# A change to a kernel

A Trainium2 kernel in raw Bass. Each change is traced through the code before it is run; then its result is given, and at the end why.

## The inputs

From the reference program:

~~~python
kernel_name = 'mk_adaln_ffn_d2_seqx_r8_230b3b'
~~~

The reference program's inputs, by name, type and shape:

~~~text
x: float32 [8, 256, 128]
itok_B_0_2: int32 [8]
itok_B_0_8: int32 [8]
L0_cond_W1: float32 [128, 32]
L0_cond_b1: float32 [32]
L0_cond_v: float32 [32]
L0_ffn_gate_weight: float32 [8, 128]
L0_ffn_w1: float32 [8, 512, 128]
L0_ffn_b1: float32 [8, 512]
L0_ffn_w2: float32 [8, 128, 512]
L0_ffn_b2: float32 [8, 128]
L1_cond_W1: float32 [10, 128, 32]
L1_cond_b1: float32 [10, 32]
L1_cond_W2: float32 [10, 32, 128]
L1_cond_b2: float32 [10, 128]
L1_cond_gamma: float32 [10, 128]
L1_cond_beta: float32 [10, 128]
L1_ffn_gate_w: float32 [128, 8]
L1_ffn_w1: float32 [8, 128, 512]
L1_ffn_b1: float32 [8, 512]
L1_ffn_w2: float32 [8, 512, 128]
L1_ffn_b2: float32 [8, 128]
L1_ffn_gamma: float32 [128]
L1_ffn_beta: float32 [128]
~~~

## The kernel

This version passes the check below. Parts that the changes do not touch are left out, as marked.

~~~python
import numpy as np
import concourse.bass as bass
from concourse import mybir
from contextlib import ExitStack
F32 = mybir.dt.float32
F32R = mybir.dt.float32r
BF16 = mybir.dt.bfloat16
F16 = mybir.dt.float16
I32 = mybir.dt.int32
U32 = mybir.dt.uint32
ACT = mybir.ActivationFunctionType
ALU = mybir.AluOpType
AX = mybir.AxisListType
B, S, D, E, H, A = 8, 256, 128, 8, 512, 32
N = B * S
NT = N // 128
# ... lines 17 to 19 left out
BIG = 1.0e30
EPS = 1e-5
GA = 3
TA = GA * 4
# ... lines 24 to 29 stand in the diff
XP = 256.0
NR = 8
FULL = [(0, 2), (0,)]
AT = {
# ... lines 34 to 75 left out
    "yo": 1.3,
# ... lines 77 to 79 left out
    "weigh": 5.0,
    "moe": 2.2,
}
LAG = 3
NH = 4
NTMP = 3
# ... lines 86 to 92 stand in the diff
    "rank": 12.8, "e": 13.0, "w": 16.6, "x2T": 12.9, "x2a": 13.2, "cT": 20.5, "scatter": 2.0,
}
LATE = {
    "h": 1.5, "act_h": 1.5, "xa": 3.3, "stats": 3.6, "rstd": 4.4, "s1": 5.5, "s2": 7.0, "stats2": 8.5, "rstd2": 9.4,
    "n2": 11.2, "nT": 13.5, "xn": 12.9, "nb": 15.35, "hi": 14.6, "lo": 15.8, "lg": 15.3, "d": 14.5, "top": 14.7,
# ... lines 98 to 100 left out
def step_order():
    out = []
    for p in range(2):
        out += [(0, e, g, e) for g in range(GA) for e in (2 * p, 2 * p + 1)]
# ... lines 105 to 113 left out
def build_adaln_ffn(nc, t, out):
    STEPS = step_order()
    NS0 = 32
    US = 4 * NS0
    UD = US + 2 * NTL
    UNITS = [("dense", s, c) for s in range(NS0) for c in range(4)]
# ... lines 120 to 126 left out
    RES = [("dense", s) for s in range(NS0)] + [("tile", i) for i in range(NTL)] + [("dense", s) for s in range(NS0, NS0 + E)]
    res_of = {x: q for q, x in enumerate(RES)}
    def last_unit(q):
        kind, v = RES[q]
        return unit0(v) + 3 if kind == "dense" else US + 2 * v + 1
    with ExitStack() as ctx:
        def sb(name, shape, dt=F32):
            return ctx.enter_context(nc.sbuf_tensor(name, shape, dt))
        def sem(name):
            return ctx.enter_context(nc.semaphore(name))
        scr = [nc.dram_tensor(f"gates{i}", [NT, E, 128], F32, kind="Internal").ap() for i in range(2)]
# ... lines 138 to 174 left out
        gw1 = sb("gw1", [D, E])
# ... lines 176 to 190 left out
        xh = sb("xh", [128, 2, N // 2], F16)
        xl = sb("xl", [128, 2, N // 2], F16)
# ... lines 193 to 195 left out
        ml = hr[:, B * 128 + S:B * 128 + 2 * S]
        xbh = sb("xbh", [128, 512], F16)
        xbl = sb("xbl", [128, 512], F16)
# ... lines 199 to 207 stand in the diff
        OB = sb("OB", [128, TA, E], BF16)
# ... lines 209 to 221 stand in the diff
        tef = sb("tef", [128, 2, NTL])
# ... lines 223 to 229 stand in the diff
        mo = sb("mo", [128, 2, D])
        whl = sb("whl", [128, 2 * E * 512], F16)
        wh = whl[:, 0:E * 512].rearrange("p (e n) -> p e n", e=E)
        wl = whl[:, E * 512:2 * E * 512].rearrange("p (e n) -> p e n", e=E)
        w2 = sb("w2", [128, E, 512])
        w2s = w2[:, :, :].rearrange("p e n -> p (e n)").bitcast(F16).rearrange("p (e n) -> p e n", e=E)
        yg = whl[:, :].bitcast(F32)[:, 0:2 * TA * D].rearrange("p (k d) -> p k d", d=D)
# ... lines 237 to 241 left out
        fgc = sb("fgc", [D, 2])
# ... lines 243 to 259 left out
        iota8 = sb("iota8", [128, 4, E])
# ... lines 261 to 263 left out
        bank = [ctx.enter_context(nc.psum_tensor(f"bank{i}", [128, 512], F32)) for i in range(8)]
        ld = {}
# ... lines 266 to 273 left out
        s_m2 = sem("s_m2")
# ... lines 275 to 282 left out
        s_w16h = sem("s_w16h")
        s_w16 = sem("s_w16")
        s_w2b = [sem(f"s_w2b{e}") for e in range(E)]
# ... lines 286 to 302 stand in the diff
        t_b2 = sem("t_b2")
        s_ab = sem("s_ab")
        s_raw = [sem(f"s_raw{i}") for i in range(2)]
# ... lines 306 to 308 left out
        s_gtb = [sem(f"s_gtb{i}") for i in range(GA)]
# ... lines 310 to 368 left out
        def at(q, pos, fn):
            Q[q].append((pos, len(Q[q]), fn))
        def spread(q, who, pos, step, parts):
# ... lines 372 to 382 left out
        def is_split(u):
            kind, v, c = UNITS[u]
# ... lines 385 to 390 left out
        def slot_free(eng, u):
            if nsp[u] > NH:
                eng.wait_ge(s_m2, split_units[nsp[u] - 1 - NH] + 1)
# ... lines 394 to 403 left out
        nha = np.cumsum(HIA).tolist()
        nhd = np.cumsum([s and not x for s, x in zip(SPLIT, HIA)]).tolist()
        def after(name, g):
            return PLACE[g].get(name, AT.get(name))
        terms = []
        kept = sorted(range(ND), key=lambda s: (STEPS[s][2], s))
        for s in range(NS0 + E):
            if s >= ND:
                terms.append((unit0(s) + 4 + LAG + AT["term"], "y", s))
            else:
# ... lines 414 to 420 stand in the diff
        for g in range(GA):
            terms.append((WP[4 * g + 3] + AT["moe"] + 0.8, "moe", g))
        terms.sort(key=lambda x: x[0])
# ... lines 424 to 429 left out
        def group_of(kind, v):
            return STEPS[v][2] if kind == "y" else v
# ... lines 432 to 462 left out
        def tpos(i):
            return max(US - 0.4 + 0.05 * i, US + 2 * i - 5 + AT["tile"])
# ... lines 465 to 469 left out
        misc.sort(key=lambda x: x[0])
        HOLD = {"xa": 4.5, "nb": 1.6, "moe": 7.5, "bis": 1.8, "rk": 2.0}
        mb, held = {}, [(-1e9, None), (-1e9 + 1, None)]
# ... lines 473 to 483 left out
        def tile_number(eng, name, i):
            if (name, "ready") not in regs:
                eng.wait_ge(t_te, 1)
# ... lines 487 to 497 left out
        def pe_m1(u):
            kind, v, c = UNITS[u]
            o = bank[u % 4]
            def fn(pe):
                if kind == "tile":
# ... lines 503 to 505 left out
                    if c == 0:
                        pe.wait_ge(t_xl, v + 1)
# ... lines 508 to 540 left out
        def result_read(eng, q):
            kind, v = RES[q]
            if kind == "tile":
                eng.wait_ge(t_yo, v + 1)
# ... lines 545 to 548 left out
        def pe_m2(u):
            kind, v, c = UNITS[u]
            q = res_of[(kind, v)]
            o = bank[4 + q % 2]
            def fn(pe):
# ... lines 554 to 561 left out
                if kind == "tile":
# ... lines 563 to 573 left out
                    last.then_inc(s_m2, 1)
# ... lines 575 to 578 left out
                if layer == 1 and e == 0 and c == 0:
                    pe.wait_ge(s_w2f, E)
                if not SPLIT[u]:
                    j = FULL[layer].index(c)
                    pe.matmul(o[:, :], w2[:, e, j * 128:j * 128 + 128], h32[:, nfull[u] % NH, :], start=(c == 0), stop=(c == 3))\
                        .then_inc(s_m2, 1)
# ... lines 585 to 595 left out
                pe.matmul(o[:, :], w_h, b_, start=False, stop=(c == 3)).then_inc(s_m2, 1)
            return fn
        def act_gelu(u):
            kind, v, c = UNITS[u]
            def fn(act):
# ... lines 601 to 603 left out
                if not SPLIT[u] and nfull[u] >= NH:
                    act.wait_ge(s_m2, full_units[nfull[u] - NH] + 1)
                if kind == "tile":
                    for k in range(2):
                        last = act.activation(bank[u % 4][:, k * TS:k * TS + TS], bank[u % 4][:, k * TS:k * TS + TS],
                                              ACT.Gelu, bias=b1f[1][:, 2 * c + k:2 * c + k + 4 * (E - 1) + 1][:, bass.ds(r, 1)],
                                              scale=1.0 / (WS * XS))
# ... lines 611 to 614 left out
                act.activation(o, bank[u % 4][:, :],
                               ACT.Gelu if layer else ACT.Gelu_apprx_tanh,
                               bias=b1f[layer][:, e * 4 + c:e * 4 + c + 1],
                               scale=1.0 / (WS * XS) if layer else 1.0 / (WS * XP)).then_inc(s_g, 1)
            return fn
        def hi_part(q, u):
            def fn(eng):
                eng.wait_ge(s_g, u + 1)
                slot_free(eng, u)
                dst = h16[:, slot(u), :]
                if q == "act":
                    eng.activation(dst, bank[u % 4][:, :], ACT.Copy, scale=HS).then_inc(s_hia, 1)
                else:
                    eng.tensor_scalar(dst, bank[u % 4][:, :], HS, None, ALU.mult).then_inc(s_hid, 1)
            return fn
        def lo_part(u):
            def fn(dve):
                if HIA[u]:
                    dve.wait_ge(s_hia, nha[u])
                else:
                    dve.wait_ge(s_hid, nhd[u])
                slot_free(dve, u)
                dve.scalar_tensor_tensor(l16[:, slot(u), :], bank[u % 4][:, :], HS, h16[:, slot(u), :],
                                         ALU.mult, ALU.subtract).then_inc(s_lo, 1)
# ... lines 639 to 653 left out
        def keep(s):
            def fn(act):
                act.wait_ge(s_m2, 4 * s + 4)
                act.activation(ysv[:, s, :], bank[4 + s % 2][:, :], ACT.Copy).then_inc(s_ysv, 1)
# ... lines 658 to 660 left out
        def gated(i, v):
            def fn(dve):
# ... lines 663 to 670 left out
                else:
                    q = res_of[("dense", v)]
                    dve.wait_ge(s_m2, last_unit(q) + 1)
# ... lines 674 to 678 left out
        def copied(i, kind, v):
            def fn(act):
                if i >= NTMP:
                    act.wait_ge(s_acc, i - NTMP + 1)
                act.wait_ge(m_x2T, v + 1)
                act.activation(tmp[:, i % NTMP, :], bank[mb[("x2T", v)][0]][:, :], ACT.Copy).then_inc(s_tma, 1)
            return fn
        def add(i, kind, v):
            g = group_of(kind, v)
            def fn(eng):
# ... lines 689 to 694 left out
                eng.tensor_tensor(a, a, tmp[:, i % NTMP, :], ALU.add).then_inc(s_acc, 1)
            return fn
        def add_moe(i, g):
            def fn(dve):
                dve.wait_ge(t_moe, 4 * g + 4)
                dve.wait_ge(s_ab, g + 1)
                dve.wait_ge(s_acc, i)
                a = acc[:, g * 512:g * 512 + 512]
                dve.tensor_tensor(a, a, bank[mb[("moe", g)][0]][:, :], ALU.add).then_inc(s_acc, 1)
            return fn
        def add_b2(g):
            def fn(dve):
                dve.wait_ge(t_b2, g + 1)
                dve.wait_ge(s_acc, max(done0[g], where[("x2", g)] + 1))
                a = acc[:, g * 512:g * 512 + 512]
                dve.tensor_tensor(a, a, bank[mb[("b2", g)][0]][:, :], ALU.add).then_inc(s_ab, 1)
# ... lines 711 to 713 left out
        for i, (pos, kind, v) in enumerate(terms):
# ... lines 715 to 725 left out
        def load_gates(j):
# ... lines 727 to 729 left out
            def fn(sp):
# ... lines 731 to 737 left out
                sp.dma_start(Gs[:, j % NGS, :].rearrange("q (t p) -> q t p", t=4),
                             src.to_broadcast([128, 4, 128])).then_inc(s_G[j % NGS], 16)
# ... lines 740 to 749 left out
        def w_free(k):
            return -50.0 + 2 * k if k < 4 else -20.0 + 6.0 * (k - 4)
# ... lines 752 to 765 left out
            def fn(sp):
                if k >= 2:
                    raw_read(sp, k - 2)
                src = t["w_0"][:, k, :] if k < NL else t["w_1"][:, ORDER16[k - NL], :]
                sp.dma_start(wraw[:, k % 2, :], src).then_inc(s_raw[k % 2], 16)
            return fn
        def scale_w(k):
            def fn(eng):
                eng.wait_ge(s_raw[k % 2], loaded(k))
                raw = wraw[:, k % 2, :]
                if k == 0:
                    eng.activation(raw, raw, ACT.Copy, scale=WS).then_inc(s_ws, 1)
                else:
                    eng.tensor_scalar(raw, raw, WS, None, ALU.mult).then_inc(s_ws, 1)
# ... lines 780 to 783 left out
        def high_w(k):
            raw = wraw[:, k % 2, :]
            w2r, w2h, _ = w2_parts(k)
            def by_act(act):
                act.wait_ge(s_ws, k + 1)
                act.activation(wh[:, k, :], raw[:, 0:512], ACT.Copy)
                act.activation(w2h, w2r, ACT.Copy).then_inc(s_wh, 1)
# ... lines 791 to 795 left out
        def low_w(k):
            raw = wraw[:, k % 2, :]
            w2r, w2h, w2l = w2_parts(k)
            def fn(pool):
                pool.wait_ge(s_wh, k + 1)
                pool.tensor_tensor(wl[:, k, :], raw[:, 0:512], wh[:, k, :], ALU.subtract).then_inc(s_w, 1)
                if NF:
                    pool.tensor_scalar(w2[:, k, 0:NF * 128], raw[:, 512:512 + NF * 128], HS, None, ALU.mult)
                pool.tensor_tensor(w2l, w2r, w2h, ALU.subtract).then_inc(s_wv, 1)
            return fn
        last_kept = max(where[("y", s)] for s in range(ND))
        def w16_high(k):
            e = ORDER16[k - NL]
            def fn(act):
                act.wait_ge(s_raw[k % 2], loaded(k))
                act.wait_ge(*in_tmp(last_kept))
                act.activation(w16[:, e * 2048:e * 2048 + 1024], wraw[:, k % 2, :], ACT.Copy, scale=WS).then_inc(s_w16h, 1)
            return fn
        def w16_low(k):
            e = ORDER16[k - NL]
            def fn(dve):
                dve.wait_ge(s_w16h, k - NL + 1)
                dve.scalar_tensor_tensor(w16[:, e * 2048 + 1024:e * 2048 + 2048], wraw[:, k % 2, :], WS,
                                         w16[:, e * 2048:e * 2048 + 1024], ALU.mult, ALU.subtract).then_inc(s_w16, 1)
            return fn
        for k in range(NL + E):
            if k < NL:
                at("act" if k == 0 else "pool", EX[0] - 0.5 if k == 0 else w_free(k) + 0.1, scale_w(k))
                at("act" if k == 0 else "pool", EX[0] - 0.4 if k == 0 else w_free(k) + 0.2, high_w(k))
                at("pool", w_free(k) + 0.3, low_w(k))
            else:
                at("act", w_pos(k) + AT["w16h"], w16_high(k))
                at("dve", w_pos(k) + AT["w16l"], w16_low(k))
            if k:
                at("sp", -60.0 + k if k < 2 else w_pos(k - 2) + AT["raw"], load_w(k))
        def load_w2b(e):
            def fn(sp):
                if e == 0:
                    sp.wait_ge(s_m2, US)
# ... lines 835 to 847 stand in the diff
            load_sem(f"x{g}")
        load_sem("mask")
        def load_x(eng, g):
# ... lines 851 to 859 left out
        def pool_loads(pool):
            pool.wait_ge(t_zm, 1)
# ... lines 862 to 871 left out
            act.dma_start(identb[:, :], t["identb"]).then_inc(ld["identb"], 16)
            act.dma_start(gw0[:, :], t["gw0"]).then_inc(ld["g0"], 16)
            act.dma_start(b1f[0][:, :], t["b1_0"]).then_inc(ld["g0"], 16)
# ... lines 875 to 881 stand in the diff
                sp.dma_start(b2T[i][:, :], t[f"b2T_{i}"]).then_inc(ld["bias"], 16)
            sp.dma_start(b2f[:, :], t["b2_1"]).then_inc(ld["bias"], 16)
            sp.dma_start(b1f[1][:, :], t["b1_1"]).then_inc(ld["bias"], 16)
            sp.dma_start(gw1[:, :], t["gw1"]).then_inc(ld["gw1"], 16)
            sp.dma_start(fgc[:, :], t["fgc"]).then_inc(ld["fgc"], 16)
# ... lines 887 to 901 stand in the diff
                    sp.wait_ge(m_one, 3)
                r = sp.value_load(lid[0:1, b:b + 1], min_val=0, max_val=LANGS - 1)
                sp.dma_start(cw1[:, b, :], t["cw1"][bass.ds(r, 1), :, :].rearrange("a p c -> p (a c)")).then_inc(ld["lang"], 16)
                sp.dma_start(cb1[:, b:b + 1], t["cb1"][bass.ds(r, 1), :].rearrange("a p -> p a")).then_inc(ld["lang"], 16)
                sp.dma_start(cw2[0:A + 1, b, :], t["cw2"][bass.ds(r, 1), :, :].rearrange("a p c -> p (a c)"))\
                    .then_inc(ld["lang"], 16)
            return fn
        def sp_scales(sp):
            sp.wait_ge(p_no, B)
            for b in range(B):
                r = sp.value_load(lid[0:1, b:b + 1], min_val=0, max_val=LANGS - 1)
                sp.dma_start(gbc[:, b, :], t["gbc"][bass.ds(r, 1), :].to_broadcast([128, 2 * D])).then_inc(ld["lang"], 16)
        def behind(k):
# ... lines 915 to 921 stand in the diff
        EB = [0, 1, 2, 3, 4, 5, 4, 5]
        kinds = {}
        def mask_kind(eng, name, b):
# ... lines 925 to 929 left out
            return bass.ds(kinds[name][b], 1)
# ... lines 931 to 989 left out
            def fn(pe):
                o = misc_bank(pe, ("pt", b))
                pe.wait_ge(p_no, b + 1)
                for j in range(2):
                    last = pe.transpose(o[:, j * 128:j * 128 + 128], ptm[:, b % 2, j * 128:j * 128 + 128], ident[:, :])
                last.then_inc(p_tr, 1)
# ... lines 996 to 1007 left out
        def evac(b):
            def fn(act):
                act.wait_ge(p_tr, b + 1)
                if b >= 2:
                    act.wait_ge(p_lg, b - 1)
                    act.wait_ge(p_x, b - 1)
                act.activation(pT[:, b % 2, :], bank[mb[("pt", b)][0]][:, 0:256], ACT.Copy).then_inc(p_ev, 1)
# ... lines 1015 to 1031 left out
        def xsplit(b):
            def fn(dve):
                dve.wait_ge(p_ev, b + 1)
                o_h = xh[:, b // 4, (b % 4) * S:(b % 4) * S + S]
                o_l = xl[:, b // 4, (b % 4) * S:(b % 4) * S + S]
                src = bank[mb[("pt", b)][0]][:, 0:256]
                link(dve, "dve", dve.tensor_scalar(o_h, src, XP, None, ALU.mult))
                dve.scalar_tensor_tensor(o_l, src, XP, o_h, ALU.mult, ALU.subtract).then_inc(p_x, 1)
            return fn
        def logcopy(b):
            def fn(dve):
                dve.wait_ge(p_lg, b + 1)
                dve.tensor_copy(L32[:, 2 * b * E:2 * b * E + 2 * E], bank[mb[("pl", b)][0]][:, 0:2 * E]).then_inc(p_lc, 1)
# ... lines 1045 to 1055 left out
        def act_prologue(act):
# ... lines 1057 to 1060 left out
            act.activation(attn, bank[0][:, :], ACT.Tanh, bias=b1c[:, :]).then_inc(p_th, 1)
            act.wait_ge(p_off, 1)
            act.wait_ge(p_sc, 2)
            act.activation(rows, bank[6][0:B, 0:S], ACT.Copy).then_inc(p_row, 1)
            act.activation(cl[:, :], bank[6][0:B, 0:S], ACT.Identity, bias=off_t[:, 2:3]).then_inc(p_row, 1)
        def act_exponent(i):
            def fn(act):
# ... lines 1068 to 1070 left out
                for l in range(2):
                    act.activation(ET(i)[:, l * S:l * S + S], bank[EB[i]][:, l * S:l * S + S], ACT.Exp,
                                   bias=scol[:, l * B + i:l * B + i + 1], scale=-1.0).then_inc(p_ex, 1)
# ... lines 1074 to 1081 left out
        def dve_prologue(dve):
# ... lines 1083 to 1087 left out
            dve.tensor_scalar(vz[:, :], vm[:, :], vc[:, 0:1], None, ALU.mult).then_inc(p_v, 1)
# ... lines 1089 to 1096 left out
            dve.wait_ge(t_zm, 2)
# ... lines 1098 to 1105 left out
            dve.tensor_tensor(ml[0:B, :], mrow, mh[0:B, :].bitcast(F32), ALU.subtract).then_inc(p_m, 1)
# ... lines 1107 to 1128 left out
            def fn(pe):
                o = misc_bank(pe, ("bis", r))
                if r == 0:
                    pe.wait_ge(p_one, 1)
                pe.wait_ge(b_cnt, r + 1)
                n = 3 if r > 1 else 1
                pe.matmul(o[:, 0:n], onesb[:, :], cnt3[:, r % 2, 0:n], start=True, stop=True).then_inc(b_sum, 1)
# ... lines 1136 to 1174 left out
        def gates0_ev(act):
            act.wait_ge(b_gt, 1)
            act.activation(gT0[:, :], bank[mb[("gT0", 0)][0]][:, 0:128], ACT.Copy,
                           scale=1.0 / (WS * HS)).then_inc(b_ev, 1)
# ... lines 1179 to 1184 left out
        def mid(g):
            m = M0[g]
            def pe_h(pe):
                o = misc_bank(pe, ("h", g))
                if g == 0:
                    pe.wait_ge(ld["lang"], 16 * 4 * B)
# ... lines 1191 to 1195 left out
            def act_h(act):
                o = bank[mb[("h", g)][0]]
                act.wait_ge(m_h, g + 1)
                if g == 0:
                    act.wait_ge(ld["lang"], 16 * 4 * B)
# ... lines 1201 to 1203 left out
                for i in range(2):
                    b = 2 * g + i
                    act.activation(hTs[0:A, i * S:i * S + S], o[0:A, i * S:i * S + S], ACT.Relu,
                                   bias=cb1[:, b:b + 1]).then_inc(m_hs, 1)
# ... lines 1208 to 1235 left out
                def fn(pool):
                    pool.wait_ge(ready, g + 1)
                    link(pool, "pool", pool.tensor_scalar(rs[:, k, :], mv[:, k, :, 1], EPS, None, ALU.add))
                    pool.tensor_tensor(rs[:, k, :], rs[:, k, :], mhalf[:, :], ALU.pow).then_inc(done, 1)
                return fn
            def dve_s1(dve):
                o = bank[mb[("xa", g)][0]]
                dve.wait_ge(m_mv, g + 1)
                if g == 0:
                    dve.wait_ge(ld["lang"], 16 * 4 * B)
# ... lines 1246 to 1272 left out
            def dve_z(dve):
# ... lines 1274 to 1276 left out
                    dve.wait_ge(m_nT, g)
                for i in range(4):
                    last = dve.tensor_scalar(n2f[:, i * 128:i * 128 + 128], x2[:, i * 128:i * 128 + 128], mv[:, 1, i, 0:1],
# ... lines 1280 to 1286 stand in the diff
                for i in range(4):
                    last = pe.transpose(o[:, i * 128:i * 128 + 128], xn32[:, i * 128:i * 128 + 128], ident[:, :])
# ... lines 1289 to 1299 stand in the diff
                pe.wait_ge(m_x2, g + 1)
                for i in range(4):
                    last = pe.transpose(o[:, i * 128:i * 128 + 128], x2[:, i * 128:i * 128 + 128], ident[:, :])
# ... lines 1303 to 1309 left out
            def act_xn(act):
                o = bank[mb[("nT", g)][0]]
                if g == 0:
                    act.wait_ge(ld["fgc"], 16)
# ... lines 1314 to 1317 left out
                act.activation(xn32[:, :], o[:, :], ACT.Identity, bias=fgc[:, 1:2], scale=fgc[:, 0:1]).then_inc(m_xn, 1)
            def dve_split(dve):
                dve.wait_ge(m_xn, g + 1)
                link(dve, "dve", dve.tensor_scalar(xbh[:, :], xn32[:, :], XS, None, ALU.mult))
                dve.scalar_tensor_tensor(xbl[:, :], xn32[:, :], XS, xbh[:, :], ALU.mult, ALU.subtract).then_inc(m_sp, 1)
            def pe_lg(pe):
                o = misc_bank(pe, ("lg", g))
                if g == 0:
                    pe.wait_ge(ld["gw1"], 16)
# ... lines 1327 to 1340 left out
            def choice():
# ... lines 1342 to 1345 left out
                def _(dve):
                    dve.wait_ge(m_d, g + 1)
                    if g == 0:
                        dve.wait_ge(ld["iota8"], 16)
# ... lines 1350 to 1355 left out
                def _(dve):
                    dve.tensor_tensor(dd[:, :], mx8[:, :, 1], mx8[:, :, 0], ALU.subtract).then_inc(m_dd, 1)
                    for i in range(4):
                        last = dve.max_index(ix8[:, i, :], mx8[:, i, :], lg[:, i, :])
                    return last
# ... lines 1361 to 1372 left out
                    def _(dve):
                        ins = dve.tensor_tensor(OB[:, sl, :], OH[:, 0, sl, :], OH[:, 1, sl, :], ALU.add)
                        ins.then_inc(m_oh, 1)
                        return ins
# ... lines 1377 to 1381 left out
            def weights():
# ... lines 1383 to 1386 left out
                def _(dve):
                    dve.wait_ge(m_oh, g + 1)
                    dve.wait_ge(m_e, g + 1)
                    return dve.tensor_scalar(c4[:, :, 0], ee[:, :], 1.0, None, ALU.add)
                @part
                def _(dve):
                    return dve.reciprocal(shares(0), c4[:, :, 0])
                @part
                def _(dve):
                    return dve.tensor_tensor(shares(1), ee[:, :], shares(0), ALU.mult)
                @part
                def _(dve):
                    if g:
                        dve.wait_ge(m_cT, g)
                    w = wA[:, sl, :] if g < GA else wk[:, :, :]
                    return dve.tensor_tensor(wo[:, :, :, :], chosen_of(),
                                             w.rearrange("p t k -> p k t").unsqueeze(3).to_broadcast([128, 2, 4, E]), ALU.mult)
                @part
                def _(dve):
                    dve.tensor_tensor(cw[:, :, :], wo[:, 0, :, :], wo[:, 1, :, :], ALU.add).then_inc(m_cw, 1)
# ... lines 1407 to 1411 left out
            def act_cE(act):
# ... lines 1413 to 1415 left out
                act.activation(cwT[:, :], bank[mb[("cT", g)][0]][0:32, 0:128], ACT.Copy,
                               scale=1.0 if g < GA else 1.0 / (WS * HS)).then_inc(m_cE, 1)
# ... lines 1418 to 1446 left out
            spread("dve", "dve", m + after("top", g), 0.15, choice())
            at("pool", m + after("e", g), pool_e)
            spread("dve", "dve", m + after("w", g), 0.15, weights())
# ... lines 1450 to 1452 left out
            if g < GA:
                at("sp", m + after("cT", g) + 3.0, sp_gtb)
        for g in range(NG):
            mid(g)
        def pe_rank(g):
# ... lines 1458 to 1464 stand in the diff
                pe.matmul(o[:, 0:4 * E], onesb[:, :], off16[:, :].unsqueeze(1).to_broadcast([128, 4, E]), start=False, stop=False,
                          skip_group_check=True)
                for j in range(4 * g + 4):
                    f = max(0, j - 4 * g + 1)
                    last = pe.matmul(o[:, f * E:5 * E], onesb[:, :], OB[:, j:j + 1, :].to_broadcast([128, 5 - f, E]),
# ... lines 1470 to 1472 left out
        def rank(g):
# ... lines 1474 to 1478 left out
            def whole(dve):
                dve.tensor_reduce(idx[:, :, sl], oh2[:, :, :, :], AX.X, ALU.max).then_inc(t_ix, 1)
# ... lines 1481 to 1485 left out
        def _(dve):
            dve.wait_ge(t_zm, 3)
            dve.wait_ge(t_rk, GA)
            return dve.tensor_scalar(ci[:, :], bank[mb[("rk", GA - 1)][0]][:, 4 * E:5 * E], float(TS - 1), None, ALU.add)
        @tiles
        def _(dve):
            return dve.tensor_scalar(ci[:, :], ci[:, :], -TS, None, ALU.bitwise_and)
        @tiles
        def _(dve):
            return dve.tensor_copy(e8[:, 0, :], ci[:, :])
        @tiles
        def _(dve):
            dve.tensor_scalar(e8[:, 2, :], e8[:, 0, :], -1.0, float(CAP), ALU.mult, ALU.add)
            return dve.tensor_tensor_scan(e8[:, 1, :], e8[:, 0, :], zer[:, 0:E], 0.0, ALU.add, ALU.add)
        @tiles
        def _(dve):
            return dve.tensor_tensor(cmp_[:, :, :], e8[:, 1:2, :].to_broadcast([128, NTL, E]),
                                     it256[:, :].unsqueeze(2).to_broadcast([128, NTL, E]), ALU.is_le)
        @tiles
        def _(dve):
            dve.tensor_reduce(tef[:, 0, :], cmp_[:, :, :], AX.X, ALU.add)
            return dve.tensor_tensor(cmp2[:, :, :], cmp_[:, :, :], e8[:, 2:3, :].to_broadcast([128, NTL, E]), ALU.mult)
        @tiles
        def _(dve):
            return dve.tensor_reduce(tef[:, 1, :], cmp2[:, :, :], AX.X, ALU.add)
        @tiles
        def _(dve):
            dve.tensor_scalar(tei[:, 0, :], tef[:, 0, :], float(E - 1), 2048.0, ALU.min, ALU.mult)
            dve.tensor_scalar(tei[:, 1, :], tef[:, 0, :], float(E - 1), 4.0, ALU.min, ALU.mult)
            return dve.tensor_tensor(tef[:, 1, :], tef[:, 1, :], it256[:, :], ALU.add)
# ... lines 1516 to 1545 stand in the diff
                    pool.wait_ge(t_ix, g + 1)
# ... lines 1547 to 1553 stand in the diff
            at("pe", mpos[("rk", g)], pe_rank(g))
            spread("dve", "dve", RK[g] + AT["rankd"], 0.15, rank(g))
# ... lines 1556 to 1562 stand in the diff
                last = dve.tensor_scalar(b2T[i][:, :], b2T[i][:, :], WS * HS, None, ALU.mult)
            link(dve, "dve", last)
        at("dve", 50.3, dve_b2)
        def tile(i):
            p = tpos(i)
            def sp_in(sp):
                if i == 0:
# ... lines 1570 to 1630 stand in the diff
                dve.scalar_tensor_tensor(mo[:, i % 2, :], yg[:, n, :], wA[:, i, 1:2], mo1[:, i % 2, :],
                                         ALU.mult, ALU.add).then_inc(t_mo, 1)
            return fn
        def moe(i):
            g = i // 4
            def fn(pe):
                o = misc_bank(pe, ("moe", g)) if i % 4 == 0 else bank[mb[("moe", g)][0]]
                pe.wait_ge(t_mo, i + 1)
                pe.transpose(o[:, (i % 4) * 128:(i % 4) * 128 + 128], mo[:, i % 2, :], ident[:, :]).then_inc(t_moe, 1)
            return fn
        def b2_term(g):
            def fn(pe):
                o = misc_bank(pe, ("b2", g))
                pe.wait_ge(s_gtb[g], 16)
                if g == 0:
                    pe.wait_ge(ld["bias"], 64)
                pe.matmul(o[:, :], b2f[:, :], gTb[:, g * 512:g * 512 + 512], start=True, stop=True).then_inc(t_b2, 1)
            return fn
# ... lines 1649 to 1656 stand in the diff
            pool.memset(selr[:, :].bitcast(F32), 0.0).then_inc(t_zm, 1)
            pool.memset(hr[:, B * 128:B * 128 + 2 * S].bitcast(F32), 0.0).then_inc(t_zm, 1)
            pool.memset(zer[:, :], 0.0).then_inc(t_zm, 1)
            pool.wait_ge(t_zm, 3)
# ... lines 1661 to 1665 left out
            pool.memset(base[:, :], float(np.float32(np.e)))
            link(pool, "pool", pool.memset(mhalf[:, :], -0.5))
            pool.wait_ge(ld["ident"], 16)
            pool.tensor_copy(ident16[:, :], ident[:, :]).then_inc(t_zm, 1)
        at("pool", -99, pool_consts)
        at("pool", -98, pool_loads)
        def act_b1(act):
            act.wait_ge(ld["bias"], 64)
        at("act", 100, act_b1)
        def store(g):
            def fn(sp):
                sp.wait_ge(s_acc, done1[g])
                sp.dma_start(out[:, g * 512:g * 512 + 512], acc[:, g * 512:g * 512 + 512]).then_inc(s_out, 16)
# ... lines 1679 to 1688 left out
        def _(eng):
            for _, _, fn in Q["sp"]:
                fn(eng)
        @block.tensor
        def _(eng):
            for _, _, fn in Q["pe"]:
                fn(eng)
        @block.scalar
        def _(eng):
            for _, _, fn in Q["act"]:
                fn(eng)
        @block.vector
        def _(eng):
            for _, _, fn in Q["dve"]:
                fn(eng)
        @block.gpsimd
        def _(eng):
            for _, _, fn in Q["pool"]:
                fn(eng)
def constants():
# ... lines 1709 to 1712 left out
    allowed = np.stack([l <= j, l >= j, l != j])
    mask = np.where(allowed, 0.0, BIG).astype(np.float32)
    cnt = allowed.sum(axis=1).astype(np.float32)
    maskt = np.zeros((3, 128, 514), np.float32)
# ... lines 1717 to 1719 left out
    sel = np.zeros((B, B, 128), np.float32)
    for b in range(B):
        sel[b, b, :] = 1.0
    vm = np.zeros((NG, A, 2, B), np.float32)
# ... lines 1724 to 1729 stand in the diff
        bits[r] = [k << (30 - 2 * r) for k in (1, 2, 3)]
    return {
        "maskt": bf(maskt),
        "sel": sel.reshape(B, B * 128),
        "vm": vm.reshape(128, 2 * B),
        "ident": np.eye(128, dtype=np.float32),
        "identb": bf(np.eye(128)),
        "bitc": np.broadcast_to(bits.reshape(1, 48).astype(np.int32), (128, 48)).copy(),
# ... lines 1738 to 1744 stand in the diff
    import concourse.bacc as bacc
    from concourse.bass_utils import run_bass_kernel_spmd
    i = {k: np.asarray(v) for k, v in inputs.items()}
    c = np.ascontiguousarray
    x = i["x"].reshape(N, D)
    order = list(FULL[0]) + [k for k in range(4) if k not in FULL[0]]
    a = {
        "xT": c(x.T),
        "xtm": c(x.reshape(NT, 128, D).transpose(1, 0, 2)),
        "ids": c(np.concatenate([i["itok_B_0_2"], i["itok_B_0_8"]])),
# ... lines 1755 to 1776 left out
    a["cst"] = c(np.concatenate([np.tile(i["L0_cond_b1"], NG).reshape(NG * A, 1), np.tile(i["L0_cond_v"], NG).reshape(NG * A, 1), vm],
                                axis=1))
# ... lines 1779 to 1790 left out
~~~

## The check

Each version is built for the chip and then run in the instruction-level simulator with its race detector on. The run must end, and the outputs must be finite and agree with the reference within bounds. A version can fail by a data race, a semaphore race, a deadlock, NaN or inf, wrong values, a read of memory that it has not written, or a refusal by the build. The simulator fills memory that was never written with NaN and refuses most reads of bytes that still belong to an earlier tile.

## Change 1, to the kernel above

~~~diff
--- before.py
+++ after.py
@@ -24,6 +24,7 @@
 ZC = 7
 TS = 256
 NTL = GA * 512 * 2 // TS + E - 1
+RW = 2 * D + 2
 NZ = (E * GA * 512 + TS) // (128 * ZC)
 CAP = GA * 512
 WS, XS, HS = 64.0, 16.0, 8.0
@@ -86,7 +87,8 @@
 NGS = 6
 ND = 12
 NX = 3
-NY = 3
+NXR = 4
+NY = 5
 MID = {
     "h": 1.6, "act_h": 1.5, "xa": 3.1, "stats": 3.6, "rstd": 4.4, "s1": 4.6, "s2": 5.6, "stats2": 6.7, "rstd2": 7.6,
     "n2": 8.9, "nT": 10.3, "xn": 10.0, "nb": 11.65, "hi": 11.3, "lo": 12.6, "lg": 11.6, "d": 11.2, "top": 11.4,
@@ -199,9 +201,12 @@
         ident16 = sb("ident16", [128, 128], F16)
         h16 = sb("h16", [128, NH, 512], F16)
         l16 = sb("l16", [128, NH, 512], F16)
-        scx = nc.dram_tensor("sorted_in", [E * CAP + TS, 2 * D], F16, kind="Internal").ap()
-        scy = nc.dram_tensor("sorted_out", [NTL * TS, D], F32, kind="Internal").ap()
-        xs = sb("xs", [128, TA, 2 * D], F16)
+        scx = nc.dram_tensor("sorted_in", [E * CAP + TS, RW], F16, kind="Internal").ap()
+        scy = nc.dram_tensor("sorted_out", [2 * N + NTL * TS, D], F32, kind="Internal").ap()
+        xs32 = sb("xs", [128, 2 * 8 * RW // 2])
+        xs = xs32[:, :].bitcast(F16).rearrange("p (r k t d) -> p r k t d", r=2, k=2, t=4)
+        xsd = xs32[:, :].bitcast(I32).rearrange("p (r k t d) -> p r k t d", r=2, k=2, t=4)
+        dstc = sb("dstc", [128, 8 * GA + ZC + 2 * NTL], I32)
         n2f = sb("n2f", [128, 4 * D])
         off16 = sb("off16", [128, E], BF16)
         OH = sb("OH", [128, 2, TA, E])
@@ -209,13 +214,11 @@
         wA = sb("wA", [128, TA, 2])
         triu = sb("triu", [128, 128], BF16)
         oh2 = sb("oh2", [128, 2, 4, E])
-        region = sb("region", [128, E])
-        zer = sb("zer", [128, ZC * D])
+        zer = sb("zer", [128, ZC * RW // 2])
         e8 = sb("e8", [128, 4, E])
         ci = sb("ci", [128, E], I32)
         idx = sb("idx", [128, 2, TA], U32)
-        pk2 = sb("pk2", [128, 2, TA])
-        idx2 = sb("idx2", [128, 2, TA], U32)
+        ixy = sb("ixy", [128, NTL * 2], I32)
         it256 = sb("it256", [128, NTL])
         cmp_ = sb("cmp_", [128, NTL, E])
         cmp2 = sb("cmp2", [128, NTL, E])
@@ -223,7 +226,8 @@
         tei = sb("tei", [128, 3, NTL], I32)
         wraw = sb("wraw", [128, 2, 1024])
         wr = wraw[:, :, :].rearrange("p a n -> p (a n)")
-        xr = wr.bitcast(F16)[:, 0:NX * 512].rearrange("p (k z d) -> p k z d", k=NX, z=2)
+        xr = wr.bitcast(F16)[:, 0:NXR * 2 * RW].rearrange("p (k z d) -> p k z d", k=NXR, z=2)
+        xrd = wr.bitcast(I32)[:, 0:NXR * RW].rearrange("p (k z d) -> p k z d", k=NXR, z=2)[:, :, :, D:D + 1]
         xt = sb("xt", [128, NX, 2 * TS], F16)
         yo = sb("yo", [128, NY, 2 * D])
         mo1 = sb("mo1", [128, 2, D])
@@ -286,17 +290,17 @@
         s_w2f = sem("s_w2f")
         t_rk = sem("t_rk")
         t_ix = sem("t_ix")
-        t_pl = sem("t_pl")
+        t_zd = sem("t_zd")
         t_te = sem("t_te")
         t_z = sem("t_z")
         t_zm = sem("t_zm")
         t_sc = sem("t_sc")
-        t_xr = [sem(f"t_xr{i}") for i in range(NX)]
+        t_xr = [sem(f"t_xr{i}") for i in range(NXR)]
         t_tr = sem("t_tr")
         t_xl = sem("t_xl")
         t_yo = sem("t_yo")
         t_ys = [sem(f"t_ys{i}") for i in range(NY)]
-        t_yg = [sem(f"t_yg{i}") for i in range(TA)]
+        t_yg = [sem(f"t_yg{g}") for g in range(GA)]
         t_mo1 = sem("t_mo1")
         t_mo = sem("t_mo")
         t_moe = sem("t_moe")
@@ -414,7 +418,7 @@
                 terms.append((4 * ND + AT["kept0"] + KEPT * kept.index(s), "y", s))
         M0 = [4.0 * max(s for s in range(NS0) if STEPS[s][2] == g) + 10 for g in range(NG)]
         MO = UD + 4.0
-        WP = [MO + AT["weigh"] + 1.7 * i for i in range(TA)]
+        WP = [MO + AT["weigh"] + 1.0 + 1.6 * i for i in range(TA)]
         BP = [US - 0.46, US - 0.44, US + 5.1]
         for g in range(NG):
             terms.append((M0[g] + after("x2a", g), "x2", g))
@@ -835,13 +839,13 @@
                 sp.dma_start(w2[:, e, 0:128], t["w_1"][:, e, 512:640]).then_inc(s_w2b[e], 16)
             return fn
         def scale_w2b(e):
-            def fn(pool):
-                pool.wait_ge(s_w2b[e], 16)
-                pool.tensor_scalar(w2[:, e, 0:128], w2[:, e, 0:128], WS * HS, None, ALU.mult).then_inc(s_w2f, 1)
+            def fn(act):
+                act.wait_ge(s_w2b[e], 16)
+                act.activation(w2[:, e, 0:128], w2[:, e, 0:128], ACT.Copy, scale=WS * HS).then_inc(s_w2f, 1)
             return fn
         for e in range(E):
             at("sp", US + 8.2 + 2.0 * e, load_w2b(e))
-            at("pool", US + 14.2 + 2.0 * e, scale_w2b(e))
+            at("act", US + 14.3 + 2.0 * e, scale_w2b(e))
         for name in ("c0", "c1", "ids", "xtm", "bitc", "ident", "ty", "sel", "identb", "g0"):
             load_sem(name)
         for g in range(NG):
@@ -875,7 +879,7 @@
         at("sp", -100, sp_loads)
         at("sp", -57.5, sp_loads2)
         at("act", -101, act_loads)
-        for name in ("bias", "gw1", "fgc", "iota8", "sort", "lang"):
+        for name in ("bias", "gw1", "fgc", "iota8", "sort", "lang", "dst"):
             load_sem(name)
         def sp_consts(sp):
             for i in range(2):
@@ -887,15 +891,21 @@
             sp.dma_start(iota8[:, :, :], t["iota8"]).then_inc(ld["iota8"], 16)
             sp.dma_start(triu[:, :], t["triu"]).then_inc(ld["sort"], 16)
             sp.dma_start(it256[:, :], t["it256"]).then_inc(ld["sort"], 16)
-            sp.dma_start(region[:, :], t["region"]).then_inc(ld["sort"], 16)
+            sp.dma_start(dstc[:, :], t["dstc"]).then_inc(ld["dst"], 16)
             sp.dma_start(off16[:, :], t["off16"]).then_inc(ld["sort"], 16)
         zr = scx.rearrange("(n p c) d -> n p (c d)", p=128, c=ZC)
         def sp_zero(i):
             def fn(sp):
                 if i == 0:
-                    sp.wait_ge(t_zm, 3)
+                    sp.wait_ge(t_zd, 1)
                 sp.dma_start(zr[i, :, :], zer[:, :].bitcast(F16)).then_inc(t_z, 16)
             return fn
+        def pool_spare(pool):
+            pool.wait_ge(ld["dst"], 16)
+            pool.wait_ge(t_zm, 3)
+            pool.tensor_copy(zer[:, :].bitcast(I32).rearrange("p (c d) -> p c d", c=ZC)[:, :, D:D + 1],
+                             dstc[:, 8 * GA:8 * GA + ZC].unsqueeze(2)).then_inc(t_zd, 1)
+        at("pool", w_free(3) + 0.35, pool_spare)
         def sp_lang(b):
             def fn(sp):
                 if b == 0:
@@ -915,7 +925,7 @@
             return w_pos(k - 2) + AT["raw"] + 0.1
         at("sp", behind(2), sp_consts)
         for i in range(NZ):
-            at("sp", behind(3 + i // 5) + 0.1 * (i % 5), sp_zero(i))
+            at("sp", behind(5 + i // 5) + 0.1 * (i % 5), sp_zero(i))
         for b in range(B):
             at("sp", behind(6 + b // 4) + 0.1 * (b % 4), sp_lang(b))
         at("sp", 14, sp_scales)
@@ -1280,7 +1290,7 @@
                                              rs[:, 1, i:i + 1], ALU.subtract, ALU.mult)
                 last.then_inc(m_n2, 1)
             def rows_of(k):
-                return xs[:, 4 * g:4 * g + 4, k * D:k * D + D]
+                return xs[:, g % 2, :, :, k * D:k * D + D]
             def pe_nb(pe):
                 o = misc_bank(pe, ("nb", g))
                 pe.wait_ge(m_xn, g + 1)
@@ -1289,11 +1299,16 @@
                 last.then_inc(m_nb, 1)
             def act_rows(act):
                 act.wait_ge(m_nb, g + 1)
-                o = bank[mb[("nb", g)][0]][:, :].rearrange("p (t d) -> p t d", t=4)
+                if g >= 2:
+                    act.wait_ge(t_sc, 16 * 8 * (g - 1))
+                o = bank[mb[("nb", g)][0]][:, :].rearrange("p (t d) -> p t d", t=4).unsqueeze(1).to_broadcast([128, 2, 4, D])
                 act.activation(rows_of(0), o, ACT.Copy, scale=XS).then_inc(m_xh, 1)
             def dve_rows(dve):
+                if g == 0:
+                    dve.wait_ge(ld["dst"], 16)
                 dve.wait_ge(m_xh, g + 1)
-                o = bank[mb[("nb", g)][0]][:, :].rearrange("p (t d) -> p t d", t=4)
+                dve.tensor_copy(xsd[:, g % 2, :, :, D:D + 1], dstc[:, 8 * g:8 * g + 8].rearrange("p (k t) -> p k t", k=2).unsqueeze(3))
+                o = bank[mb[("nb", g)][0]][:, :].rearrange("p (t d) -> p t d", t=4).unsqueeze(1).to_broadcast([128, 2, 4, D])
                 dve.scalar_tensor_tensor(rows_of(1), o, XS, rows_of(0), ALU.mult, ALU.subtract).then_inc(m_xs, 1)
             def pe_x2T(pe):
                 o = misc_bank(pe, ("x2T", g))
@@ -1458,7 +1473,7 @@
             def fn(pe):
                 o = misc_bank(pe, ("rk", g))
                 pe.wait_ge(m_oh, g + 1)
-                pe.wait_ge(ld["sort"], 64)
+                pe.wait_ge(ld["sort"], 48)
                 sl = slice(4 * g, 4 * g + 4)
                 pe.matmul(o[:, 0:4 * E], triu[:, :], OB[:, sl, :].rearrange("p t e -> p (t e)"), start=True, stop=False,
                           skip_group_check=True)
@@ -1516,30 +1531,6 @@
         @tiles
         def _(dve):
             dve.tensor_scalar(tei[:, 2, :], tef[:, 1, :], float(E * CAP), None, ALU.min).then_inc(t_te, 1)
-        place_parts = []
-        def places(fn):
-            place_parts.append(fn)
-        @places
-        def _(dve):
-            dve.wait_ge(t_te, 1)
-            return dve.tensor_tensor(e8[:, 3, :], e8[:, 1, :], e8[:, 0, :], ALU.subtract)
-        @places
-        def _(dve):
-            return dve.tensor_tensor(e8[:, 3, :], e8[:, 3, :], region[:, :], ALU.subtract)
-        @places
-        def _(dve):
-            for k in range(2):
-                last = dve.tensor_tensor(OH[:, k, :, :], OH[:, k, :, :], e8[:, 3:4, :].to_broadcast([128, TA, E]), ALU.mult)
-            return last
-        @places
-        def _(dve):
-            return dve.tensor_reduce(pk2[:, :, :], OH[:, :, :, :], AX.X, ALU.add)
-        @places
-        def _(dve):
-            return dve.tensor_tensor(pk2[:, :, :], pk2[:, :, :], idx[:, :, :], ALU.add)
-        @places
-        def _(dve):
-            dve.tensor_copy(idx2[:, :, :], pk2[:, :, :]).then_inc(t_pl, 1)
         def scatter(g, i, k):
             def fn(pool):
                 if i == 4 * g and k == 0:
@@ -1547,7 +1538,7 @@
                     pool.wait_ge(m_xs, g + 1)
                     if g == 0:
                         pool.wait_ge(t_z, 16 * NZ)
-                pool.indirect_dma_start(scx, bass.IndirectOffsetOnAxis(idx[:, k, i:i + 1], 0), xs[:, i, :], None)\
+                pool.indirect_dma_start(scx, bass.IndirectOffsetOnAxis(idx[:, k, i:i + 1], 0), xs[:, g % 2, k, i % 4, :], None)\
                     .then_inc(t_sc, 16)
             return fn
         for g in range(GA):
@@ -1556,7 +1547,6 @@
             for n in range(8):
                 at("pool", RK[g] + after("scatter", g) + (0.9 * n if g < GA - 1 else 0.01 * n), scatter(g, 4 * g + n // 2, n % 2))
         spread("dve", "dve", RK[GA - 1] + 1.75, 0.15, tile_parts)
-        spread("dve", "dve", US + 12.3, 0.4, place_parts)
         def dve_b2(dve):
             dve.wait_ge(ld["bias"], 64)
             for i in range(2):
@@ -1570,61 +1560,68 @@
                     sp.wait_ge(t_sc, 16 * 2 * TA)
                     sp.wait_ge(s_w, E)
                     sp.wait_ge(s_w16, E)
-                if i >= NX:
-                    sp.wait_ge(t_tr, i - NX + 1)
+                if i >= NXR:
+                    sp.wait_ge(t_xl, i - NXR + 1)
                 r = tile_number(sp, "sp", i)
-                sp.dma_start(xr[:, i % NX, :, :], scx[bass.ds(r, TS), :].rearrange("(z p) d -> p z d", p=128))\
-                    .then_inc(t_xr[i % NX], 16)
+                sp.dma_start(xr[:, i % NXR, :, :], scx[bass.ds(r, TS), :].rearrange("(z p) d -> p z d", p=128))\
+                    .then_inc(t_xr[i % NXR], 16)
             def pe_t(pe):
                 o = misc_bank(pe, ("t", i))[:, :].bitcast(F16)
                 if i == 0:
                     pe.wait_ge(t_zm, 4)
-                pe.wait_ge(t_xr[i % NX], 16 * (i // NX + 1))
+                pe.wait_ge(t_xr[i % NXR], 16 * (i // NXR + 1))
                 for k in range(2):
                     for z in range(2):
                         c = k * TS + z * 128
-                        last = pe.transpose(o[:, c:c + 128], xr[:, i % NX, z, k * D:k * D + D], ident16[:, :])
+                        last = pe.transpose(o[:, c:c + 128], xr[:, i % NXR, z, k * D:k * D + D], ident16[:, :])
                 last.then_inc(t_tr, 1)
             def evac_x(eng):
                 if i >= NX:
                     eng.wait_ge(s_m1, US + 2 * (i - NX) + 2)
+                own = 8 * GA + ZC + 2 * i
+                eng.wait_ge(t_xr[i % NXR], 16 * (i // NXR + 1))
+                eng.tensor_tensor(ixy[:, 2 * i:2 * i + 2].unsqueeze(2), xrd[:, i % NXR, :, :], dstc[:, own:own + 2].unsqueeze(2), ALU.min)
                 eng.wait_ge(t_tr, i + 1)
                 o = bank[mb[("t", i)][0]][:, :].bitcast(F16)
                 eng.tensor_copy(xt[:, i % NX, :], o[:, 0:2 * TS]).then_inc(t_xl, 1)
             def dve_y(dve):
                 if i >= NY:
-                    dve.wait_ge(t_ys[i % NY], 16 * (i // NY))
+                    dve.wait_ge(t_ys[i % NY], 32 * (i // NY))
                 dve.wait_ge(s_m2, US + 2 * i + 2)
                 dve.tensor_scalar(yo[:, i % NY, :], bank[4 + res_of[("tile", i)] % 2][:, 0:2 * D], 1.0 / (WS * HS), None,
                                   ALU.mult).then_inc(t_yo, 1)
-            def sp_out(sp):
-                sp.wait_ge(t_yo, i + 1)
-                sp.dma_start(scy[i * TS:i * TS + TS, :].rearrange("(z p) d -> p z d", p=128),
-                             yo[:, i % NY, :].rearrange("p (z d) -> p z d", z=2)).then_inc(t_ys[i % NY], 16)
-            at("sp", p - 1 if i < NX else tpos(i - NX) + 0.5, sp_in)
+            def to_tokens(z):
+                def fn(pool):
+                    pool.wait_ge(t_yo, i + 1)
+                    pool.indirect_dma_start(scy, bass.IndirectOffsetOnAxis(ixy[:, 2 * i + z:2 * i + z + 1].bitcast(U32), 0),
+                                            yo[:, i % NY, z * D:z * D + D], None).then_inc(t_ys[i % NY], 16)
+                return fn
+            at("sp", p - 1 if i < NXR else tpos(i - NXR) + 0.5, sp_in)
             at("pe", mpos[("t", i)], pe_t)
             at("dve", p + AT["tdve"], evac_x)
             at("dve", US + 2 * i + 1 + LAG + AT["yo"], dve_y)
-            at("sp", US + 2 * i + 1 + LAG + 1.7, sp_out)
+            for z in range(2):
+                at("pool", US + 2 * i + 1 + LAG + 1.6 + 0.8 * z, to_tokens(z))
         for i in range(NTL):
             tile(i)
-        def gather(i, k):
-            n = 2 * i + k
-            def fn(pool):
-                if n == 0:
-                    for z in range(NY):
-                        pool.wait_ge(t_ys[z], 16 * ((NTL + NY - 1 - z) // NY))
-                    pool.wait_ge(t_pl, 1)
-                    pool.wait_ge(s_m2, US)
-                pool.indirect_dma_start(yg[:, n, :], None, scy, bass.IndirectOffsetOnAxis(idx2[:, k, i:i + 1], 0))\
-                    .then_inc(t_yg[i], 16)
-            return fn
+        def collect(g):
+            def fn(sp):
+                if g == 0:
+                    sp.wait_ge(s_m2, US)
+                    for y in range(NY):
+                        sp.wait_ge(t_ys[y], 32 * ((NTL + NY - 1 - y) // NY))
+                sp.dma_start(yg[:, 8 * g:8 * g + 8, :].rearrange("p (t k) d -> p t (k d)", t=4),
+                             scy[1024 * g:1024 * g + 1024, :].rearrange("(t p k) d -> p t (k d)", t=4, p=128)).then_inc(t_yg[g], 16)
+            return fn
+        for g in range(GA):
+            at("sp", UD + LAG + 2.4 + 0.1 * g, collect(g))
         def weigh(i):
             def fn(dve):
                 n = 2 * i
                 if i >= 2:
                     dve.wait_ge(t_moe, i - 1)
-                dve.wait_ge(t_yg[i], 32)
+                if i % 4 == 0:
+                    dve.wait_ge(t_yg[i // 4], 16)
                 dve.tensor_scalar(mo1[:, i % 2, :], yg[:, n, :], wA[:, i, 0:1], None, ALU.mult).then_inc(t_mo1, 1)
                 dve.wait_ge(t_mo1, i + 1)
                 n += 1
@@ -1649,8 +1646,6 @@
         for g in range(GA):
             at("pe", mpos[("b2", g)], b2_term(g))
         for i in range(TA):
-            at("pool", MO + 1.6 * i, gather(i, 0))
-            at("pool", MO + 1.6 * i + 0.8, gather(i, 1))
             at("dve", WP[i], weigh(i))
             at("pe", WP[i] + AT["moe"], moe(i))
         def pool_consts(pool):
@@ -1724,6 +1719,11 @@
     for g in range(NG):
         for p in range(2):
             vm[g, :, p, 2 * g + p] = 1.0
+    p = np.arange(128)[:, None, None]
+    dst = [((4 * g + np.arange(4)[None, None, :]) * 128 + p) * 2 + np.arange(2)[None, :, None] for g in range(GA)]
+    dst.append(np.full((128, ZC), 1 << 20))
+    dst.append(2 * N + p * 2 * NTL + np.arange(2 * NTL)[None, None, :])
+    dstc = np.concatenate([x.reshape(128, -1) for x in dst], axis=1).astype(np.int32)
     bits = np.zeros((16, 3), np.int64)
     bits[0] = [1 << 30, 0, 0]
     for r in range(1, 16):
@@ -1738,7 +1738,7 @@
         "iota8": np.broadcast_to(np.arange(E, dtype=np.float32), (128, 4, E)).copy(),
         "triu": bf(np.triu(np.ones((128, 128)), 1)),
         "off16": bf(np.broadcast_to(CAP // 128 * np.arange(E, dtype=np.float32), (128, E))),
-        "region": np.broadcast_to(CAP * np.arange(E, dtype=np.float32), (128, E)).copy(),
+        "dstc": dstc,
         "it256": np.broadcast_to(TS * np.arange(NTL, dtype=np.float32), (128, NTL)).copy(),
     }
 def kernel(**inputs):
~~~

### Trace

1. The hunks in order.
- Constants: RW = 258, NXR = 4, NY 3→5. scx rows become 258 F16; scy becomes 4096+4864 = 8960 rows.
- `xs` becomes a two-slot ring with views `xs`/`xsd`. dstc and ixy are new; region, pk2 and idx2 are gone; zer grows. xr/xrd have four slots in wraw.
- Semaphores: t_pl is replaced by t_zd, t_xr has 4, t_ys has 5, t_yg has 3. WP moves.
- scale_w2b moves from Pool to ACT. The "dst" load is added and "sort" drops to three loads.
- pool_spare is new, and sp_zero moves and waits on t_zd.
- act_rows and dve_rows write two copies plus a destination word, and act_rows waits on t_sc.
- pe_rank waits for 48. The place parts are removed. scatter reads the ring.
- Tiles: sp_in, pe_t, evac_x (writes ixy), dve_y, to_tokens (indirect scatter). collect replaces gather. The constant dstc is added.

2. Shapes. NTL = 12+7 = 19 and NZ = 12544/896 = 14. xs32 has 2064 words, so 4128 F16 = 2·2·4·258, and in I32 the last dimension is 129. Word 128 is F16 256..257, past the two 128-wide halves. zer has 903 words = 7·129, or 1806 F16, which matches the row `(c d)` of zr. dstc is 24+7+38 = 69 columns, and the numpy pieces give 24, 7 and 38. xr takes 2064 of 4096 F16. All agree.

3. Space. xs grows by 2112 B, yo by 2048, dstc by 276, ixy by 152 and zer by 28, less 224 for the removed tensors, about 4.4 KB. The other allocations are left out, so no total can be formed.

4. Does the spare word spoil the zeros? pool_spare waits `t_zm` 3 and writes words 128, 257, and so on. The later scan reads `zer[:, 0:E]`, words 0..7, so they are disjoint. sp_zero(0) waits `t_zd` 1 before the first DMA. The SP queue runs in order, so the other 13 follow.

5. Can t_zd deadlock? pool_spare sits at -43.65, behind low_w(3) at -43.7. It needs ld["dst"], issued at behind(2), next to load_w(2). The zeroing is at behind(5), after load_w(5), whose raw_read(3) needs only Pool work placed ahead of pool_spare. No cycle shows.

6. The "sort" semaphore now gets triu, it256 and off16: 48, and pe_rank waits for 48. dve_rows waits for ld["dst"] at g = 0. evac_x comes later on the same engine, so dstc has been loaded for it too.

7. Operands. The ACT read of PSUM is [128,2,4,128] with a step of 0 over k; the output has steps 1032, 258, 1. That is three free dimensions. scalar_tensor_tensor has one PSUM input and one SBUF input, so the limit of one PSUM tensor input holds. Outputs are F16 in SBUF. The minimum in evac_x passes through fp32. The largest value is 1<<20, below 2^24, so it stays exact.

8. Destinations. For a real row, dst = ((4g+t)·128+p)·2+k, at most 3071. An unused row holds 1<<20, and min gives 4096+38p+2i+z, at most 4096+4826+37 = 8959, inside 8960 rows. Each (p, i, z) has its own spare row, so no index repeats within one DMA. Tiles past the end start at row E·CAP = 12288, and rows 12288..12543 are covered by the zeroing. Each real pair is in one tile only.

9. ixy: written by DVE before the tensor_copy that raises t_xl. PE needs xt, then s_m2, then dve_y raises t_yo, and Pool waits `t_yo` i+1. The last tile, i = 18, uses ixy 36..37. The chain is ordered, DVE being strict FIFO.

10. xr reuse: sp_in(4) waits `t_xl` 1. evac_x(0) read xrd before that copy, and it waited on t_tr. Its slots now reach 4128 B, into the second half of wraw; the first tile waits `s_w16, E`, so the last raw loads have been consumed.

11. yo reuse: dve_y(5) waits `t_ys[0]` 32. Only the two scatters of tile 0 can have added to that semaphore, since tile 5's scatters follow dve_y(5). This partial count is exact.

12. collect: t_ys totals are 32·4 for y = 0..3 (23//5 … 20//5) and 32·3 for y = 4. Tiles 0, 5, 10, 15 give 4; tiles 4, 9, 14 give 3. The rows read, 1024g + (t·128+p)·2+k, match yg index 8g+2t+k. Each t_yg[g] has one DMA and is waited at 16.

13. The xs ring: is slot 0 free when group 2 rewrites it? The lines are `if g >= 2: act.wait_ge(t_sc, 16 * 8 * (g - 1))` in act_rows and `.then_inc(t_sc, 16)` on every scatter. For g = 2 the wait is 128. Group 0 issues 8 scatters worth 128, and group 1 issues 8 more on the same t_sc, worth another 128. Can group 1's increments be among the 128?

14. Group 1's first scatter waits t_ix 2 and `m_xs, g + 1` = 2; t_z is waited only at g = 0. Nothing printed on Pool waits on t_sc. None of these depends on act_rows(2), nor on completion of group 0's DMAs. Group 1 reads slot 1, so data does not tie it to slot 0 either. All 8 scatters of group 1 may be in flight while one of group 0 is still reading slot 0. A count of 128 can then be seven finished group 0 scatters plus one from group 1, or a mixture of partial engine counts.

15. Does Pool's queue order rescue it? The Trainium skill, in "DMA: Bandwidth & Descriptors", says a DMA's semaphore counts engines that finish independently, and warns that where two DMAs in flight share one semaphore a wait for an earlier total can pass before the earlier DMA has landed. It asks for one semaphore per in-flight slot. Nothing orders DMAs across the 16 engines. So the wait does not name group 0's completions. In the earlier form t_sc was waited only at its full total, `16 * 2 * TA`, in sp_in, which no mixture can meet falsely; xs had a place for every tile and needed no partial wait.

16. Consequence: act_rows(2), then the DVE copy and subtract, overwrite slot 0 while a group 0 scatter may still read it. The semaphore ambiguity comes first, at the wait itself; the SBUF write against the DMA read is its sequel. Could the last wait be affected? It still waits 384 of 384 and is sound.

17. Remaining: scale_w2b on ACT waits s_w2b[e] and increments s_w2f once each, and PE waits for E. The value WS·HS is unchanged. Its position is 0.1 later than on Pool, behind load_w2b. No fault shows.

18. Weighing. Layout, indices, slot counts of t_ys and t_xr, and collect all close. The one open access is the reuse of xs slot 0 by group 2, guarded by a partial count on a semaphore that two groups of in-flight DMAs share. A checker that asks which increments can meet a wait should report it, unless it takes Pool DMAs to finish in issue order. The forecast is a semaphore race at `act.wait_ge(t_sc, 128)`, with a data race on xs as the second reading.

Verdict before the run: it fails with a semaphore race (chance of passing: 27 in 100).

### Result

The version failed with a semaphore race.

~~~text
SemaphoreRace: Activation (I-5942) waits for semaphore $131 t_sc >= 128, which can be met by Pool (I-8548) (incremented it to 16), Pool (I-8551) (incremented it to 32), Pool (I-8558) (incremented it to 48), Pool (I-8561) (incremented it to 64), Pool (I-8564) (incremented it to 80), Pool (I-8574) (incremented it to 96), Pool (I-8577) (incremented it to 112), Pool (I-8580) (incremented it to 128) and also by Pool (I-8595) (incremented it to 144), Pool (I-8598) (incremented it to 160), Pool (I-8601) (incremented it to 176), Pool (I-8604) (incremented it to 192), Pool (I-8607) (incremented it to 208), Pool (I-8613) (incremented it to 224), Pool (I-8616) (incremented it to 240), Pool (I-8623) (incremented it to 256): on hardware the wait may pass after either.
~~~

## Trying a fix

Steps 13 to 15 found it: Activation's wait for 128 on t_sc counts group 0's eight scatters, yet group 1's eight, listed at 144 to 256, can meet it. A repair can count each group's completions apart; one semaphore per group does so without stalling Pool.

~~~diff
--- before.py
+++ after.py
@@ -295,5 +295,5 @@
         t_z = sem("t_z")
         t_zm = sem("t_zm")
-        t_sc = sem("t_sc")
+        t_sc = [sem(f"t_sc{g}") for g in range(GA)]
         t_xr = [sem(f"t_xr{i}") for i in range(NXR)]
         t_tr = sem("t_tr")
@@ -1301,5 +1301,5 @@
                 act.wait_ge(m_nb, g + 1)
                 if g >= 2:
-                    act.wait_ge(t_sc, 16 * 8 * (g - 1))
+                    act.wait_ge(t_sc[g - 2], 16 * 8)
                 o = bank[mb[("nb", g)][0]][:, :].rearrange("p (t d) -> p t d", t=4).unsqueeze(1).to_broadcast([128, 2, 4, D])
                 act.activation(rows_of(0), o, ACT.Copy, scale=XS).then_inc(m_xh, 1)
@@ -1540,5 +1540,5 @@
                         pool.wait_ge(t_z, 16 * NZ)
                 pool.indirect_dma_start(scx, bass.IndirectOffsetOnAxis(idx[:, k, i:i + 1], 0), xs[:, g % 2, k, i % 4, :], None)\
-                    .then_inc(t_sc, 16)
+                    .then_inc(t_sc[g], 16)
             return fn
         for g in range(GA):
@@ -1558,5 +1558,6 @@
             def sp_in(sp):
                 if i == 0:
-                    sp.wait_ge(t_sc, 16 * 2 * TA)
+                    for g in range(GA):
+                        sp.wait_ge(t_sc[g], 16 * 8)
                     sp.wait_ge(s_w, E)
                     sp.wait_ge(s_w16, E)
~~~

Each semaphore receives exactly eight increments of 16, so 128 is its full total and act_rows(2) can pass only after all of group 0 has read slot 0. The first tile load still waits for all 24 scatters. Two more semaphores are used, while t_yg gave up nine. The remaining risk is a left-out use of t_sc or a later fault that this race hid, in the token scatters or the space total. Chance of passing: 82 in 100.

The patched version passed the check.

The pass confirms that the split counts close the race and that no second fault lay behind it in the simulator; the patched version was not run on a chip. It is a cure: 128 is the full total of `t_sc[g - 2]`, and group 1's scatters may still overlap group 0's. The two-slot ring stays, and the cost is two more semaphores. The printed `t_ys` and `t_xr` counts need no such mending.

## Why change 1 failed

The deciding rule is the one of step 15, from the Trainium skill's DMA page. Where a wait counts DMA increments, an increment that it did not count is safe only if ordered after the wait or after the increments counted; group 1's scatters are ordered after neither.

A chip could be harmed too: the wait may pass early, and `act_rows`, then `dve_rows`, could overwrite rows that a group 0 scatter still reads (not run). Before the change `xs` had a place for each of the twelve token tiles, and the only printed wait on `t_sc` was for the full 384.

The trace in hindsight. The forecast was right, by the true cause; steps 13, 14 and 15 decide the case and hold. The recounts hold as well: 128 per group and 384 in total, `xs` growth of 2112 B, largest spare row 8959, and `t_ys` totals of four tiles for 0 to 3 and three for 4. The result settles the doubt in step 18: the checker does not take Pool DMAs to finish in issue order. The pass of the patched version bears out the other closures in the simulator only. Step 5 leaned on the left-out body of `raw_read`, and step 3 formed no space total.

To carry over. When a buffer that had a place per tile becomes a ring, check each new wait for a partial total on a DMA semaphore: if later DMAs on that semaphore are ordered neither after the wait nor after the completions that it counts, the total does not name the earlier ones. Give each group in flight its own semaphore, or add the missing order.
